# Regrouped attention-weighting matmuls on the tensor engine, with later PSUM evacuation and a new spread of the row-maximum units over the steps

A Trainium2 kernel in raw Bass, reviewed for correctness before it was run.

## The reference

~~~python
import numpy as np
import jax
import jax.numpy as jnp
def _softmax(x, axis=-1):
    return jax.nn.softmax(x, axis=axis)
def _gelu(x):
    return jax.nn.gelu(x, approximate=True)
def _silu(x):
    return jax.nn.silu(x)
def _sigmoid(x):
    return jax.nn.sigmoid(x)
def _layernorm(x, axis=-1, eps=1e-05):
    m = jnp.mean(x, axis=axis, keepdims=True)
    v = jnp.var(x, axis=axis, keepdims=True)
    return (x - m) / jnp.sqrt(v + eps)
def _scatter_add(tgt, idx, src, axis=0):
    return tgt.at[idx].add(src)
def _segment_sum(src, seg, n):
    return jax.ops.segment_sum(src, seg, n)
kernel_name = 'mk_macaron_d1_jaxref_r8_867f2d'
def setup_inputs(seed: int=0):
    np.random.seed(seed)
    _w = jnp.asarray
    def _L0_attn_setup():
        import jax, jax.numpy as jnp
        import numpy as np
        B, L, D = (2, 256, 128)
        H, HD = (16, 64)
        LD = 32
        key = jax.random.key(seed)
        ks = jax.random.split(key, 6)
        s = lambda fan_in: 1.0 / np.sqrt(fan_in)
        x_bld = jax.random.normal(ks[0], (B, L, D), dtype=jnp.float32)
        Wq = jax.random.normal(ks[1], (D, H, HD), dtype=jnp.float32) * s(D)
        Wkv_down = jax.random.normal(ks[2], (D, LD), dtype=jnp.float32) * s(D)
        Wk_up = jax.random.normal(ks[3], (LD, H, HD), dtype=jnp.float32) * s(LD)
        Wv_up = jax.random.normal(ks[4], (LD, H, HD), dtype=jnp.float32) * s(LD)
        Wout = jax.random.normal(ks[5], (H, HD, D), dtype=jnp.float32) * s(H * HD)
        return {'x_bld': x_bld, 'Wq': Wq, 'Wkv_down': Wkv_down, 'Wk_up': Wk_up, 'Wv_up': Wv_up, 'Wout': Wout}
    _L0_attn_in = _L0_attn_setup()
    def _L0_ffn_setup():
        import jax, jax.numpy as jnp
        import numpy as np
        INT4_QMAX = 7.0
        def simulate_quantize_int4(w):
            scale = jnp.max(jnp.abs(w)) / INT4_QMAX
            q = jnp.clip(jnp.round(w / scale), -8.0, 7.0)
            return q * scale
        key = jax.random.key(seed)
        k_x, k_w, k_bias, k_a, k_b = jax.random.split(key, 5)
        d_in, features, rank = (128, 128, 16)
        x = jax.random.normal(k_x, (4, 1024, d_in), dtype=jnp.float32)
        kernel = jax.random.normal(k_w, (d_in, features), dtype=jnp.float32)
        bias = jax.random.normal(k_bias, (features,), dtype=jnp.float32)
        a = jax.random.normal(k_a, (d_in, rank), dtype=jnp.float32) * (1.0 / np.sqrt(d_in))
        b = jax.random.normal(k_b, (rank, features), dtype=jnp.float32) * 0.01
        return {'x': x, 'kernel': kernel, 'bias': bias, 'a': a, 'b': b}
    _L0_ffn_in = _L0_ffn_setup()
    _d = {'L0_attn_x_bld': _L0_attn_in['x_bld'], 'L0_attn_Wq': _L0_attn_in['Wq'], 'L0_attn_Wkv_down': _L0_attn_in['Wkv_down'], 'L0_attn_Wk_up': _L0_attn_in['Wk_up'], 'L0_attn_Wv_up': _L0_attn_in['Wv_up'], 'L0_attn_Wout': _L0_attn_in['Wout'], 'L0_ffn_kernel': _L0_ffn_in['kernel'], 'L0_ffn_bias': _L0_ffn_in['bias'], 'L0_ffn_a': _L0_ffn_in['a'], 'L0_ffn_b': _L0_ffn_in['b']}
    _x0 = _d['L0_attn_x_bld']
    _d['L0_attn_x_bld'] = jax.random.normal(jax.random.fold_in(jax.random.key(seed), 1), (16, 512, 128), dtype=_x0.dtype)
    del _x0
    return _d
def reference(L0_attn_x_bld, L0_attn_Wq, L0_attn_Wkv_down, L0_attn_Wk_up, L0_attn_Wv_up, L0_attn_Wout, L0_ffn_kernel, L0_ffn_bias, L0_ffn_a, L0_ffn_b):
    def _L0_attn_ref(x_bld, Wq, Wkv_down, Wk_up, Wv_up, Wout):
        import jax, jax.numpy as jnp
        import numpy as np
        B, L, D = (2, 256, 128)
        H, HD = (16, 64)
        LD = 32
        q_blhd = jnp.einsum('bld,dhk->blhk', x_bld, Wq)
        latent_bll = jnp.einsum('bld,dc->blc', x_bld, Wkv_down)
        k_blhd = jnp.einsum('blc,chk->blhk', latent_bll, Wk_up)
        v_blhd = jnp.einsum('blc,chk->blhk', latent_bll, Wv_up)
        attn = jnp.einsum('bqhd,bkhd->bhqk', q_blhd, k_blhd) / jnp.sqrt(jnp.asarray(HD, dtype=x_bld.dtype))
        l = x_bld.shape[1]
        mask = (jnp.arange(l)[None, :] <= jnp.arange(l)[:, None])[None, None]
        neg_inf = jnp.finfo(attn.dtype).min
        attn = jax.nn.softmax(jnp.where(mask, attn, neg_inf), axis=-1)
        y_blhd = jnp.einsum('bhqk,bkhd->bqhd', attn, v_blhd)
        return jnp.einsum('bqhd,hdo->bqo', y_blhd, Wout)
    def _L0_ffn_ref(x, kernel, bias, a, b):
        import jax, jax.numpy as jnp
        import numpy as np
        INT4_QMAX = 7.0
        def simulate_quantize_int4(w):
            scale = jnp.max(jnp.abs(w)) / INT4_QMAX
            q = jnp.clip(jnp.round(w / scale), -8.0, 7.0)
            return q * scale
        w = simulate_quantize_int4(kernel)
        y = jnp.einsum('bsd,df->bsf', x, w) + bias
        lora = jnp.einsum('bsr,rf->bsf', jnp.einsum('bsd,dr->bsr', x, a), b)
        return y + lora
    x = L0_attn_x_bld
    x = x + 0.5 * _L0_ffn_ref(_layernorm(x, axis=-1), L0_ffn_kernel, L0_ffn_bias, L0_ffn_a, L0_ffn_b)
    x = x + _L0_attn_ref(_layernorm(x, axis=-1), L0_attn_Wq, L0_attn_Wkv_down, L0_attn_Wk_up, L0_attn_Wv_up, L0_attn_Wout)
    x = x + 0.5 * _L0_ffn_ref(_layernorm(x, axis=-1), L0_ffn_kernel, L0_ffn_bias, L0_ffn_a, L0_ffn_b)
    return x
_drawn_inputs = setup_inputs
def setup_inputs(seed=0):
    import zlib
    import numpy as np
    out = dict(_drawn_inputs(seed))
    spreads = {}
    factors = {'L0_ffn_a': 8.0, 'L0_ffn_b': 8.0}
    for name, (base, spread) in spreads.items():
        noise = np.random.default_rng([zlib.crc32(name.encode()), seed]).standard_normal(out[name].shape)
        drawn = base * np.exp(spread * noise) if base else spread * noise
        out[name] = jnp.asarray(drawn.astype(out[name].dtype))
    for name, factor in factors.items():
        out[name] = (out[name] * factor).astype(out[name].dtype)
    return out
~~~

## The kernel before

This version passed the check below.

Parts that the change does not touch are left out, as marked.

~~~python
from contextlib import ExitStack
import concourse.bass as bass
from concourse import mybir
F32 = mybir.dt.float32
F32R = mybir.dt.float32r
ALU = mybir.AluOpType
ACT = mybir.ActivationFunctionType
AX = mybir.AxisListType
P = 128
B, L, D = 16, 512, 128
H, HD, LD = 16, 64, 32
RANK = 16
TT = L // P
HG = P // LD
G = H // HG
EPS = 1e-5
QMAX = 7.0
MASKED = -3.0e38
ROUND = 1.5 * 2.0 ** 23
KS = 3 * LD
KM = KS + 1
F_UNITS = 9
HALF = H // 2
RING = 3
MAX_TILES = HALF * TT
A_DELAY = 6
A_ORDER = ([(0, i) for i in range(MAX_TILES)] + [(1, i) for i in range(A_DELAY)] + [(0, None)]
           + [(1, i) for i in range(A_DELAY, MAX_TILES)] + [(1, None)])
A_UNITS = len(A_ORDER)
A_TURNS = A_UNITS // RING
MAX_T = [A_ORDER.index((half, None)) for half in range(2)]
T_UNITS = 3
STEPS = G * TT
SHARED = [L // (L - P * j) for j in range(TT)]
SHARED = [n - n % 2 if n > 1 else 1 for n in SHARED]
GROUP_SCORES = sum(HG // n for n in SHARED)
SCORES = G * GROUP_SCORES
DMA = 16
Q_DMAS = 3 * HG
def wait_batch(eng, sem, t, off, per, k):
    if isinstance(t, int):
        if t * per + off * per + k > 0:
            eng.wait_ge(sem, t * per + off * per + k)
    else:
        eng.wait_ge(sem, t * per + (off * per + k))
def nth(par):
    return DMA // 2, DMA - DMA // 2 * par
A_SHARE = [0, 4, 3, 2, 2, 3, 6, 7, 4, 5, 5, 6, 5, 4, 5, 4]
assert sum(A_SHARE) == A_UNITS - 1 and len(A_SHARE) == STEPS
def units_of(s):
    first = sum(A_SHARE[:s])
    return list(range(first, first + A_SHARE[s]))
def score_unit(s, e):
    g, j = divmod(s, TT)
    return g * GROUP_SCORES + sum(HG // n for n in SHARED[:j]) + e // SHARED[j]
FRONT_AT = [1, 2, 5, 6, 8, 9, 11, 13, 14]
TAIL_AT = [7, 10, 12]
LAG = 2
BUFS = 4
def macaron_block(nc, x, wq, wkv_down, wk_up, wv_up, wout, ffn_w, ffn_bias, ffn_a, ffn_b, out):
    ctx = ExitStack()
    with ctx:
        def sb(name, shape, dt=F32):
            return ctx.enter_context(nc.sbuf_tensor(name, shape, dt))
        def sem(name):
            return ctx.enter_context(nc.semaphore(name))
        x_tiles = x.rearrange("b (i p) d -> b p i d", p=P)
        out_tiles = out.rearrange("b (i p) d -> b p i d", p=P)
        wq_in = sb("wq_in", [P, H * HD])
        wk_in = sb("wk_in", [LD, H * HD])
        wv_in = sb("wv_in", [LD, H * HD])
        wout_in = sb("wout_in", [P, H // 2, D])
        wkv3 = sb("wkv3", [P, 3, LD])
        ffn_in = sb("ffn_in", [P, D])
        a_in = sb("a_in", [P, RANK])
        b_in = sb("b_in", [RANK, D])
        half_bias = sb("half_bias", [P, D])
        identity = sb("identity", [P, P])
        ones = sb("ones", [P, P])
        neg_half = sb("neg_half", [P, TT])
        group_ones = sb("group_ones", [P, G, LD])
        corner = sb("corner", [P, L])
        wq_t = sb("wq_t", [P, H // 2, D])
        wk_t = sb("wk_t", [P, H // 2, LD])
        wv_t = sb("wv_t", [P, H // 2, LD])
        a_t = sb("a_t", [RANK, P])
        w_query = sb("w_query", [P, H // 2, 2, LD])
        w_out = sb("w_out", [P, G, D])
        w_ffn = sb("w_ffn", [P, D])
        absmax = sb("absmax", [P, 4])
        quant = sb("quant", [P, 2, D])
        x_in = sb("x_in", [P, 2, TT, D])
        xb = sb("xb", [P, TT, D])
        x1 = sb("x1", [P, 2, TT, D])
        x1_back = sb("x1_back", [P, TT, D])
        x2 = sb("x2", [P, TT, D])
        x2b = sb("x2b", [P, TT, D])
        x3 = sb("x3", [P, TT, D])
        f_stats = sb("f_stats", [P, 2, TT, 6])
        f_mv = sb("f_mv", [P, 2, TT, 2])
        f_var = sb("f_var", [P, 2, TT])
        f_rstd = sb("f_rstd", [P, 2, TT])
        f_shift = sb("f_shift", [P, 2, TT])
        t_stats = sb("t_stats", [P, TT, 6])
        t_mv = sb("t_mv", [P, TT, 2])
# ... lines 106 to 126 left out
        banks = [ctx.enter_context(nc.psum_tensor(f"bank{i}", [P, L], F32)) for i in range(8)]
# ... lines 128 to 155 left out
        exp_done = sem("exp_done")
        p_ready = sem("p_ready")
        pv_done = sem("pv_done")
        y_full = sem("y_full")
        y_free = sem("y_free")
# ... lines 161 to 172 left out
        waits_passed = sem("waits_passed")
        def wait_batch_alone(eng, sem, t, off, per, k):
            wait_batch(eng, sem, t, off, per, k)
            eng.sem_inc(waits_passed, 1)
        def stages(t):
            known = isinstance(t, int)
            return [not known or 0 <= t + off < B for off in (0, 1, 2, -1)]
        def is_first(t):
            return isinstance(t, int) and t == -2
        def front_bank(t, u):
            own = (score0, score1, y_bank, den_bank)
            return own[u - 3] if is_first(t) and 3 <= u < 3 + G else aux
        LOOP_FROM, LOOP_TO = 2, B - 4
        def rounds(eng, one_round):
# ... lines 187 to 195 left out
        def _(sp):
# ... lines 197 to 210 left out
            def one_round(t, par):
                attend, top, prep, end = stages(t)
                def place_max(half):
                    wait_batch_alone(sp, a_free[MAX_T[half] % RING], t, 1 - half, A_TURNS, MAX_T[half] // RING + 1)
                    dst = q_stack[(1 + half + par) % 2][KS:KM, half * HALF:(half + 1) * HALF, :]
                    sp.dma_start(dst.rearrange("o h (i q) -> o (h i) q", q=P).bitcast(F32),
                                 max_t[half][:].bitcast(F32)).then_inc(max_landed[half], DMA)
                if attend:
                    place_max(1)
                if top:
                    wait_batch_alone(sp, f_free, t, 1, F_UNITS, 9)
                    wait_batch_alone(sp, pv_done, t, -1, STEPS, STEPS)
                    sp.dma_start(lat[1 - par][:], lat_staged[:]).then_inc(lat_landed, DMA)
                if end:
                    wait_batch_alone(sp, x1_saved[1 - par], t, -1, *nth(1 - par))
                    wait_batch_alone(sp, t_free, t, -2, T_UNITS, 1)
# ... lines 227 to 245 left out
                if top:
                    place_max(0)
                if end:
                    wait_batch_alone(sp, t_free, t, -1, T_UNITS, 3)
                    sp.dma_start(out_tiles[t - 1], x3[:]).then_inc(out_stored, DMA)
# ... lines 251 to 260 left out
        def _(pool):
# ... lines 262 to 275 left out
            def one_round(t, par):
                attend, top, prep, end = stages(t)
                def scale_and_bias(moments, per, off, mv, var, rstd, shift, chain, links, done):
                    wait_batch_alone(pool, moments, t, off, per, per)
                    nc.gpsimd.tensor_scalar(var, mv[:, :, 1], EPS, None, ALU.add).then_inc(chain, 1)
                    nc.gpsimd.tensor_scalar(shift[:, 0], mv[:, :, 0], -1.0, None, ALU.mult).then_inc(chain, 1)
                    wait_batch(pool, chain, t, off, links, links - 1)
                    nc.gpsimd.tensor_tensor(rstd, var, neg_half[:], ALU.pow).then_inc(chain, 1)
                    wait_batch(pool, chain, t, off, links, links)
                    nc.gpsimd.tensor_tensor(shift[:, 1], shift[:, 0], rstd, ALU.mult).then_inc(done, 1)
                def scale_y(g):
# ... lines 287 to 289 left out
                    nc.gpsimd.tensor_tensor(y_norm[:, g, :], y_sb[:, g, :], y_norm[:, g, :], ALU.mult).then_inc(y_normed, 1)
                for s in range(STEPS):
                    if prep and s == 0:
                        wait_batch_alone(pool, f_moments, t, 2, 2, 1)
# ... lines 294 to 299 left out
                    if prep and s == FRONT_AT[1] + 2:
                        wait_batch(pool, f_normed, t, 1, 2, 2)
                        scale_and_bias(f_moments, 2, 2, f_mv[:, 1], f_var[:, 1], f_rstd[:, 1], f_shift,
                                       f_pool, 4, f_rstd_made)
                    if end and s == LAG + 3:
                        scale_y(0)
                        scale_y(1)
                    if end and s == LAG + 4:
                        scale_y(2)
                        scale_y(3)
                    if end and s == TAIL_AT[0] + 2:
                        wait_batch(pool, t_normed, t, -2, 1, 1)
                        scale_and_bias(t_moments, 1, -1, t_mv, t_var[:], t_rstd[:], t_shift, t_pool, 3, t_rstd_made)
                    if attend:
                        n = min(P, L)
                        wait_batch_alone(pool, exp_done, t, 0, SCORES, score_unit(s, HG - 1) + 1)
                        diag = probs[s % BUFS][:, :, 0:n]
                        nc.gpsimd.affine_select(out=diag, in_=diag, compare_op=ALU.is_ge, fill=0.0, base=0,
                                                pattern=[[0, HG], [1, n]], channel_multiplier=-1).then_inc(p_ready, 1)
                    if end and s == TAIL_AT[1]:
                        wait_batch(pool, t_free, t, -1, T_UNITS, 1)
                        nc.gpsimd.tensor_tensor(x2b[:], x2[:], half_bias[:, None, :].broadcast_to([P, TT, D]),
                                                ALU.add).then_inc(x2b_made, 1)
            rounds(pool, one_round)
        @block.scalar
        def _(act):
            def one_round(t, par):
                attend, top, prep, end = stages(t)
                def read_max(half):
                    v = MAX_T[half]
                    wait_batch(act, a_full, t, 1 - half, A_UNITS, v + 1)
                    wait_batch(act, max_landed[half], t, 1 - half, DMA, 0)
                    nc.scalar.activation(max_t[half][:], ring[v % RING][0:MAX_TILES, 0:P], ACT.Copy,
                                         scale=-1.0).then_inc(a_free[v % RING], 1)
                def exp(s, e):
                    n, heads = L - P * (s % TT), SHARED[s % TT]
                    if e % heads:
                        return
                    u = score_unit(s, e)
                    wait_batch(act, s_full, t, 0, SCORES, u + 1)
                    if e == 0:
                        wait_batch(act, pv_done, t, 0, STEPS, s - BUFS + 1)
                    nc.scalar.activation(probs[s % BUFS][:, e:e + heads, 0:n],
                                         scores[u % 2][:, 0:heads * n].rearrange("p (e q) -> p e q", e=heads),
                                         ACT.Exp).then_inc(exp_done, 1)
                def read_y(off, g):
                    wait_batch(act, y_full, t, off, G, g + 1)
                    wait_batch(act, y_normed, t, off - 1, G, g + 1)
                    nc.scalar.activation(y_sb[:, g, :], y_bank[:], ACT.Copy).then_inc(y_free, 1)
                def normalise(dst, src, rstd, shift, tiles):
                    for i in tiles:
                        last = nc.scalar.activation(dst[:, i, :], src[:, i, :], ACT.Identity, bias=shift[:, 1, i:i + 1],
                                                    scale=rstd[:, i:i + 1])
                    return last
                for s in range(STEPS):
                    if attend:
                        exp(s, 0)
                    if prep and s == FRONT_AT[2]:
                        wait_batch(act, f_full, t, 2, F_UNITS, 1)
                        wait_batch(act, f_rstd_made, t, 2, 2, 2)
                        normalise(xn, x1[:, par], f_rstd[:, 1], f_shift, range(TT // 2))
                    if end and s == TAIL_AT[1]:
                        wait_batch(act, t_rstd_made, t, -1, 1, 1)
                        normalise(xn3, x2, t_rstd, t_shift, range(TT // 2))
                    if s == LAG and end:
                        wait_batch(act, pv_done, t, -1, STEPS, STEPS)
                        nc.scalar.activation(den[:], den_bank[:], ACT.Copy).then_inc(den_free, 1)
                    if s == 1 and attend:
                        read_max(1)
                    if top and s and MAX_T[0] in units_of(s - 1):
                        read_max(0)
                    if attend:
                        exp(s, 1)
                    if end and s - 1 == TAIL_AT[1]:
                        wait_batch(act, t_full, t, -1, T_UNITS, 2)
                        nc.scalar.activation(xn3_t[:], aux[:], ACT.Copy).then_inc(t_free, 1)
                    if prep and s - 1 in FRONT_AT:
                        u = FRONT_AT.index(s - 1)
                        wait_batch(act, f_full, t, 2, F_UNITS, u + 1)
                        if u in (0, 2):
                            nc.scalar.activation(xn_t[:], front_bank(t, u)[:], ACT.Copy).then_inc(f_free, 1)
                        elif 3 <= u < 3 + G:
                            wait_batch(act, q_stacked[(u - 3) // 2], t, 2, Q_DMAS * DMA, 0)
                            nc.scalar.activation(q_high[:, u - 3, :], front_bank(t, u)[:], ACT.Copy).then_inc(qh_made, 1)
                        elif u == 3 + G:
                            wait_batch(act, keys_landed, t, 2, DMA, 0)
                            nc.scalar.activation(keys_staged[:], front_bank(t, u)[0:KS, :], ACT.Copy).then_inc(kh_made, 1)
                        elif u == 4 + G:
                            wait_batch(act, lat_landed, t, 2, DMA, 0)
                            nc.scalar.activation(lat_staged[:].rearrange("p i c -> p (i c)"), front_bank(t, u)[:, 0:TT * LD],
                                                 ACT.Copy).then_inc(f_free, 1)
                    if prep and s == FRONT_AT[2]:
                        normalise(xn, x1[:, par], f_rstd[:, 1], f_shift, range(TT // 2, TT)).then_inc(f_normed, 1)
                    if end and s == TAIL_AT[1]:
                        normalise(xn3, x2, t_rstd, t_shift, range(TT // 2, TT)).then_inc(t_normed, 1)
                    if attend:
                        exp(s, 2)
                    if s == LAG - 1 and end:
                        read_y(-1, G - 1)
                    if s >= LAG and (s - LAG + 1) % TT == 0 and attend:
                        read_y(0, (s - LAG) // TT)
                    if attend:
                        exp(s, 3)
            rounds(act, one_round)
        @block.tensor
        def _(pe):
            pe.wait_ge(ffn_loaded, 4 * DMA)
            pe.wait_ge(const_made, 9 + G)
            nc.tensor.transpose(score0[0:RANK, 0:P], a_in[:], identity[:])
            pe.wait_ge(w_dve, 2)
            nc.tensor.transpose(score1[0:1, 0:P], absmax[:, 0:1], identity[:]).then_inc(w_pe, 1)
            pe.wait_ge(w_loaded, 7 * DMA)
            for j in range(H // 2):
                nc.tensor.transpose(ring[j // 4][:, (j % 4) * P:(j % 4 + 1) * P], wq_in[:, j * P:(j + 1) * P], identity[:])
                nc.tensor.transpose(ring[2][:, j * LD:(j + 1) * LD], wk_in[:, j * P:(j + 1) * P], identity[0:LD, 0:LD])
                last = nc.tensor.transpose(aux[:, j * LD:(j + 1) * LD], wv_in[:, j * P:(j + 1) * P], identity[0:LD, 0:LD])
            last.then_inc(w_pe, 1)
            pe.wait_ge(w_dve, 3)
            nc.tensor.matmul(score0[:, 0:D], a_t[:], b_in[:], start=True, stop=True)
            nc.tensor.matmul(score1[:, 0:1], ones[0:1, :], absmax[0:1, 2:3], start=True, stop=True).then_inc(w_pe, 1)
            pe.wait_ge(w_dve, 4)
            for odd, (q_bank, o_bank) in enumerate(((ring[0], y_bank), (ring[1], den_bank))):
                rows = slice(odd * HD, (odd + 1) * HD)
                for j in range(H // 2):
                    e, g = (2 * j + odd) % HG, (2 * j + odd) // HG
                    nc.tensor.matmul(q_bank[:, j * LD:(j + 1) * LD], wq_t[rows, j, :], wk_t[rows, j, :],
                                     start=True, stop=True)
                    last = nc.tensor.matmul(o_bank[e * LD:(e + 1) * LD, g * D:(g + 1) * D], wv_t[rows, j, :],
                                            wout_in[rows, j, :], start=True, stop=True)
            last.then_inc(w_pe, 1)
            pe.wait_ge(w_dve, 5)
            def one_round(t, par):
                attend, top, prep, end = stages(t)
                def score(s, e):
                    g, j = divmod(s, TT)
                    n, heads = L - P * j, SHARED[j]
                    if e % heads:
                        return
                    u = score_unit(s, e)
                    if e == 0 and j == 0 and g % 2 == 0:
                        wait_batch(pe, max_landed[g // 2], t, 0, DMA, DMA)
                    wait_batch(pe, exp_done, t, 0, SCORES, u - 1)
                    for i in range(heads):
                        last = nc.tensor.matmul(scores[u % 2][:, i * n:(i + 1) * n], keys[par][:, j * P:(j + 1) * P],
                                                q_stack[par][:, g * HG + e + i, j * P:L], start=True, stop=True)
                    last.then_inc(s_full, 1)
                def weigh_latents(off, s):
                    g, j = divmod(s, TT)
                    wait_batch(pe, p_ready, t, off, STEPS, s + 1)
                    if s == 0:
                        wait_batch(pe, lat_landed, t, off, DMA, DMA)
                    if j == 0:
                        wait_batch(pe, y_free, t, off, G, g)
                    for e in range(HG):
                        last = nc.tensor.matmul(y_bank[e * LD:(e + 1) * LD, j * P:L], lat[(par + off) % 2][:, j, :],
                                         probs[s % BUFS][:, e, 0:L - P * j], start=(j == 0), stop=(j == TT - 1))
                    if j == TT - 1:
                        last.then_inc(y_full, 1)
                def weigh_ones(off, s):
                    g, j = divmod(s, TT)
                    if s == 0:
                        wait_batch(pe, den_free, t, off, 1, 0)
                    for e in range(HG):
                        last = nc.tensor.matmul(den_bank[e * LD:(e + 1) * LD, j * P:L], group_ones[:, g, :],
                                                probs[s % BUFS][:, e, 0:L - P * j], start=(s == 0), stop=(s == STEPS - 1))
                    last.then_inc(pv_done, 1)
                def max_unit(v):
                    half, i = A_ORDER[v]
                    off, bank = 1, ring[v % RING]
                    if v == MAX_T[1]:
                        off = 0
                    wait_batch(pe, a_free[v % RING], t, off, A_TURNS, v // RING)
                    if i is None:
                        for w in (v - 1, v - 2) if half else ():
                            wait_batch(pe, a_free[w % RING], t, off, A_TURNS, w // RING + 1)
                        nc.tensor.transpose(bank[0:MAX_TILES, 0:P], maxima[:, half * MAX_TILES:(half + 1) * MAX_TILES],
                                            identity[:]).then_inc(a_full, 1)
                        return
                    if i == 0:
                        wait_batch(pe, q_stacked[half], t, 1, Q_DMAS * DMA, Q_DMAS * DMA)
                        if half == 0:
                            wait_batch(pe, keys_landed, t, 1, DMA, DMA)
                    h, j = half * HALF + i // TT, i % TT
                    nc.tensor.matmul(bank[:, 0:P * (j + 1)], q_stack[1 - par][0:KS, h, j * P:(j + 1) * P],
                                     keys[1 - par][0:KS, 0:P * (j + 1)], start=True, stop=True).then_inc(a_full, 1)
                def front_unit(u):
                    bank = front_bank(t, u)
                    if is_first(t) and 3 <= u <= 3 + G:
                        pe.wait_ge(w_dve, 6)
                        pe.wait_ge(f_free, 3)
                    else:
                        wait_batch(pe, f_free, t, 2, F_UNITS, u)
                    turns = sum(s <= FRONT_AT[u] for s in TAIL_AT)
                    if end:
                        wait_batch(pe, t_free, t, -1, T_UNITS, turns)
                    if u in (0, 2):
                        wait_batch(pe, f_normed, t, 2, 2, 1 + u // 2)
                        for i in range(TT):
                            last = nc.tensor.transpose(bank[:, i * P:(i + 1) * P], xn[:, i, :], identity[:])
                    elif u == 1:
                        for i in range(TT):
                            last = nc.tensor.matmul(bank[:, i * D:(i + 1) * D], xn_t[:, i * P:(i + 1) * P], w_ffn[:],
                                                    start=True, stop=True)
                    elif u < 7:
                        w = w_query[:, 2 * (u - 3):2 * (u - 2)].rearrange("p j e c -> p (j e c)")
                        last = nc.tensor.matmul(bank[:], w, xn_t[:], start=True, stop=True)
                    elif u == 7:
                        last = nc.tensor.matmul(bank[0:KS, :], wkv3[:].rearrange("p r c -> p (r c)"), xn_t[:],
                                                start=True, stop=True)
                    else:
                        for i in range(TT):
                            last = nc.tensor.matmul(bank[:, i * LD:(i + 1) * LD], xn_t[:, i * P:(i + 1) * P],
                                                    wkv3[:, 0, :], start=True, stop=True)
                    last.then_inc(f_full, 1)
                def tail_waits(u):
                    wait_batch(pe, t_free, t, -1, T_UNITS, u)
                    if prep:
                        turns = sum(s < TAIL_AT[u] for s in FRONT_AT)
                        wait_batch(pe, f_free, t, 2, F_UNITS, turns)
                    elif u == 0:
                        pe.wait_ge(f_free, F_UNITS * B)
                def project_out(i):
                    if i == 0:
                        tail_waits(0)
                        wait_batch(pe, y_normed, t, -1, G, G)
                    for g in range(G):
                        last = nc.tensor.matmul(aux[:, i * D:(i + 1) * D], y_norm[:, g, i * P:(i + 1) * P],
                                                w_out[:, g, :], start=(g == 0), stop=(g == G - 1))
                    if i == TT - 1:
                        last.then_inc(t_full, 1)
                def tail_unit(u):
                    tail_waits(u)
                    if u == 1:
                        wait_batch(pe, t_normed, t, -1, 1, 1)
                        for i in range(TT):
                            last = nc.tensor.transpose(aux[:, i * P:(i + 1) * P], xn3[:, i, :], identity[:])
                    else:
                        for i in range(TT):
                            last = nc.tensor.matmul(aux[:, i * D:(i + 1) * D], xn3_t[:, i * P:(i + 1) * P], w_ffn[:],
                                                    start=True, stop=True)
                    last.then_inc(t_full, 1)
                for s in range(STEPS):
                    tiles = units_of(s) if top else []
                    slots = 6 + (TT if s == TAIL_AT[0] else 0)
                    def max_units(slot):
                        for n, v in enumerate(tiles):
                            if n * slots // len(tiles) == slot:
                                max_unit(v)
                    off, back = (0, s - LAG) if s >= LAG else (-1, s - LAG + STEPS)
                    weigh = attend if s >= LAG else end
                    if attend:
                        score(s, 0)
                    max_units(0)
                    if attend:
                        score(s, 1)
                    max_units(1)
                    if weigh:
                        weigh_latents(off, back)
                        weigh_ones(off, back)
                    max_units(2)
                    if attend:
                        score(s, 2)
                    max_units(3)
                    max_units(4)
                    if attend:
                        score(s, 3)
                        if s == 0:
                            max_unit(MAX_T[1])
                    max_units(5)
                    if end and s in TAIL_AT[1:]:
                        tail_unit(TAIL_AT.index(s))
                    if s == TAIL_AT[0]:
                        for i in range(TT):
                            if end:
                                project_out(i)
                            max_units(6 + i)
                    if prep and s in FRONT_AT:
                        front_unit(FRONT_AT.index(s))
            rounds(pe, one_round)
        @block.vector
        def _(dve):
            nc.vector.memset(keys[0][KS:KM, :].bitcast(F32), 1.0).then_inc(const_made, 1)
            nc.vector.memset(keys[1][KS:KM, :].bitcast(F32), 1.0).then_inc(const_made, 1)
            dve.wait_ge(ffn_loaded, 4 * DMA)
            nc.vector.tensor_scalar(half_bias[:], half_bias[:], 0.5, None, ALU.mult).then_inc(w_dve, 1)
            nc.vector.tensor_reduce(absmax[:, 0:1], ffn_in[:], AX.X, ALU.max, apply_absolute_value=True).then_inc(w_dve, 1)
            dve.wait_ge(x_loaded[0], DMA)
            for i in range(TT):
                last = nc.vector.bn_stats(f_stats[:, 0, i, :], x_in[:, 0, i, :])
            last.then_inc(f_dve, 1)
            dve.wait_ge(f_dve, 1)
            for i in range(TT):
                last = nc.vector.bn_aggr(f_mv[:, 0, i, :], f_stats[:, 0, i, :])
            last.then_inc(f_moments, 1)
            chain = [0]
            def link(ins):
                chain[0] += 1
                ins.then_inc(w_chain, 1)
                dve.wait_ge(w_chain, chain[0])
            dve.wait_ge(w_pe, 1)
            nc.vector.tensor_copy(a_t[:], score0[0:RANK, 0:P])
            link(nc.vector.tensor_reduce(absmax[0:1, 1:2], score1[0:1, 0:P], AX.X, ALU.max))
            nc.vector.tensor_scalar(absmax[0:1, 2:3], absmax[0:1, 1:2], 1.0 / QMAX, None, ALU.mult).then_inc(w_dve, 1)
            dve.wait_ge(w_pe, 2)
            for i in range(2):
                nc.vector.tensor_copy(wq_t[:, i * 4:(i + 1) * 4, :].rearrange("p j d -> p (j d)"), ring[i][:])
            nc.vector.tensor_copy(wk_t[:].rearrange("p j c -> p (j c)"), ring[2][:, 0:H // 2 * LD])
            nc.vector.tensor_copy(wv_t[:].rearrange("p j c -> p (j c)"), aux[:, 0:H // 2 * LD]).then_inc(w_dve, 1)
            dve.wait_ge(w_pe, 3)
            link(nc.vector.tensor_copy(absmax[:, 3:4], score1[:, 0:1]))
            link(nc.vector.reciprocal(absmax[:, 1:2], absmax[:, 3:4]))
            link(nc.vector.tensor_scalar(quant[:, 0], ffn_in[:], absmax[:, 1:2], ROUND, ALU.mult, ALU.add))
            link(nc.vector.tensor_scalar(quant[:, 1], quant[:, 0], -ROUND, QMAX, ALU.add, ALU.min))
            link(nc.vector.tensor_scalar(quant[:, 0], quant[:, 1], -QMAX - 1.0, absmax[:, 3:4], ALU.max, ALU.mult))
            link(nc.vector.tensor_tensor(quant[:, 1], score0[:, 0:D], quant[:, 0], ALU.add))
            nc.vector.tensor_scalar(w_ffn[:], quant[:, 1], 0.5, None, ALU.mult).then_inc(w_dve, 1)
            dve.wait_ge(f_rstd_made, 1)
            for i in range(TT):
                last = nc.vector.tensor_scalar(xn[:, i, :], x_in[:, 0, i, :], f_mv[:, 0, i, 0:1], f_rstd[:, 0, i:i + 1],
                                               ALU.subtract, ALU.mult)
            last.then_inc(f_normed, 1)
            dve.wait_ge(w_pe, 4)
            for odd, (q_bank, o_bank) in enumerate(((ring[0], y_bank), (ring[1], den_bank))):
                last = nc.vector.tensor_scalar(w_query[:, :, odd, :],
                                               q_bank[:, 0:H // 2 * LD].rearrange("p (j c) -> p j c", c=LD),
                                               HD ** -0.5, None, ALU.mult)
                for e in (odd, odd + 2):
# ... lines 627 to 629 left out
            def one_round(t, par):
                attend, top, prep, end = stages(t)
                def statistics(src, stats, chain):
                    for i in range(TT):
                        last = nc.vector.bn_stats(stats[:, i, :], src[:, i, :])
                    last.then_inc(chain, 1)
                def moments(stats, mv, chain, per, k, off, done):
                    wait_batch_alone(dve, chain, t, off, per, k)
                    for i in range(TT):
                        last = nc.vector.bn_aggr(mv[:, i, :], stats[:, i, :])
# ... lines 640 to 656 left out
                def spread(g):
                    if g == 0:
                        wait_batch_alone(dve, den_made, t, -1, TT + G, TT)
                    nc.vector.stream_shuffle(y_norm[:, g, :], den_inv[:], [g] * LD).then_inc(den_made, 1)
                for s in range(STEPS):
                    tiles = units_of(s) if top else []
                    for v in tiles[:1]:
                        max_unit(v)
# ... lines 665 to 675 left out
                    if prep and s == FRONT_AT[1] + 1:
# ... lines 677 to 679 left out
                        nc.vector.tensor_tensor(x1[:, par].rearrange("p i d -> p (i d)"), aux[:],
                                                xb[:].rearrange("p i d -> p (i d)"), ALU.add).then_inc(f_free, 1)
                    if end:
                        if s == LAG:
                            invert(0)
                        elif s == LAG + 2:
                            invert(3)
                        elif s == LAG + 3:
                            spread(2)
                        elif s == TAIL_AT[0] + 1:
                            wait_batch(dve, t_full, t, -1, T_UNITS, 1)
                            wait_batch(dve, x1_loaded, t, -1, DMA, DMA)
                            nc.vector.tensor_tensor(x2[:].rearrange("p i d -> p (i d)"), aux[:],
                                                    x1_back[:].rearrange("p i d -> p (i d)"), ALU.add).then_inc(t_free, 1)
                        elif s == TAIL_AT[2] + 1:
                            wait_batch(dve, t_full, t, -1, T_UNITS, 3)
                            wait_batch(dve, x2b_made, t, -1, 1, 1)
# ... lines 697 to 711 left out
                    if prep and s == FRONT_AT[1] + 1:
                        wait_batch(dve, f_free, t, 2, F_UNITS, 2)
                        statistics(x1[:, par], f_stats[:, 1], f_dve)
                    if end and s == TAIL_AT[0] + 1:
                        wait_batch(dve, t_free, t, -1, T_UNITS, 1)
                        statistics(x2, t_stats, t_dve)
                    if end and s == LAG + 2:
                        spread(0)
                    if end and s == LAG + 3:
                        spread(3)
                    for v in tiles[2:3]:
                        max_unit(v)
                    if prep and s == FRONT_AT[1] + 1:
                        moments(f_stats[:, 1], f_mv[:, 1], f_dve, 2, 2, 2, f_moments)
                    if end and s == TAIL_AT[0] + 1:
                        moments(t_stats, t_mv, t_dve, 1, 1, -1, t_moments)
                    if end and s == LAG:
                        invert(1)
                    if end and s == LAG + 2:
                        spread(1)
                    for v in tiles[3:4]:
                        max_unit(v)
                    if end and s == LAG + 1:
                        invert(2)
                    for v in tiles[4:]:
                        max_unit(v)
            rounds(dve, one_round)
_INS = ['L0_attn_x_bld', 'L0_attn_Wq', 'L0_attn_Wkv_down', 'L0_attn_Wk_up', 'L0_attn_Wv_up', 'L0_attn_Wout',
        'L0_ffn_kernel', 'L0_ffn_bias', 'L0_ffn_a', 'L0_ffn_b']
_OUTS = [((16, 512, 128), 'float32')]
def kernel(**inputs):
# ... lines 743 to 748 left out
    for name in _INS:
        a = _np.ascontiguousarray(inputs[name])
        arrays[f"in_{name}_dram"] = a
        args.append(nc.dram_tensor(f"in_{name}_dram", a.shape, _mybir.dt.from_np(a.dtype), kind="ExternalInput").ap())
    for i, (shape, dtype) in enumerate(_OUTS):
        dt = _mybir.dt.from_np(_np.dtype(dtype))
        args.append(nc.dram_tensor(f"out_{i}_dram", shape, dt, kind="ExternalOutput").ap())
# ... lines 756 to 760 left out
~~~

## The change

The change weighs attention probabilities two steps at a time, so the tensor engine runs `weigh_latents` and `weigh_ones` in longer runs; the two `weigh_ones` of a `weigh_pair` share a stationary operand. At a group turn, the ones of the next step run while ScalarE empties `y_bank`. The `y_bank` reads on ScalarE move to where the new order fills the bank, and `pv_done` moves to whichever of a step's two matmul sets comes last. `A_SHARE` is levelled to fit the new rhythm.

~~~diff
--- before.py
+++ after.py
@@ -44,9 +44,9 @@
     else:
         eng.wait_ge(sem, t * per + (off * per + k))
 def nth(par):
     return DMA // 2, DMA - DMA // 2 * par
-A_SHARE = [0, 4, 3, 2, 2, 3, 6, 7, 4, 5, 5, 6, 5, 4, 5, 4]
+A_SHARE = [0, 4, 4, 4, 5, 4, 5, 4, 6, 4, 5, 3, 5, 4, 5, 3]
 assert sum(A_SHARE) == A_UNITS - 1 and len(A_SHARE) == STEPS
 def units_of(s):
     first = sum(A_SHARE[:s])
     return list(range(first, first + A_SHARE[s]))
@@ -363,12 +363,15 @@
                         normalise(xn3, x2, t_rstd, t_shift, range(TT // 2))
                     if s == LAG and end:
                         wait_batch(act, pv_done, t, -1, STEPS, STEPS)
                         nc.scalar.activation(den[:], den_bank[:], ACT.Copy).then_inc(den_free, 1)
+                        read_y(-1, G - 1)
                     if s == 1 and attend:
                         read_max(1)
                     if top and s and MAX_T[0] in units_of(s - 1):
                         read_max(0)
+                    if s >= TT + 2 and s % TT == 2 and attend:
+                        read_y(0, (s - TT) // TT)
                     if attend:
                         exp(s, 1)
                     if end and s - 1 == TAIL_AT[1]:
                         wait_batch(act, t_full, t, -1, T_UNITS, 2)
@@ -393,12 +396,8 @@
                     if end and s == TAIL_AT[1]:
                         normalise(xn3, x2, t_rstd, t_shift, range(TT // 2, TT)).then_inc(t_normed, 1)
                     if attend:
                         exp(s, 2)
-                    if s == LAG - 1 and end:
-                        read_y(-1, G - 1)
-                    if s >= LAG and (s - LAG + 1) % TT == 0 and attend:
-                        read_y(0, (s - LAG) // TT)
                     if attend:
                         exp(s, 3)
             rounds(act, one_round)
         @block.tensor
@@ -454,16 +453,20 @@
                         last = nc.tensor.matmul(y_bank[e * LD:(e + 1) * LD, j * P:L], lat[(par + off) % 2][:, j, :],
                                          probs[s % BUFS][:, e, 0:L - P * j], start=(j == 0), stop=(j == TT - 1))
                     if j == TT - 1:
                         last.then_inc(y_full, 1)
+                    elif j == 0:
+                        last.then_inc(pv_done, 1)
                 def weigh_ones(off, s):
                     g, j = divmod(s, TT)
+                    wait_batch(pe, p_ready, t, off, STEPS, s + 1)
                     if s == 0:
                         wait_batch(pe, den_free, t, off, 1, 0)
                     for e in range(HG):
                         last = nc.tensor.matmul(den_bank[e * LD:(e + 1) * LD, j * P:L], group_ones[:, g, :],
                                                 probs[s % BUFS][:, e, 0:L - P * j], start=(s == 0), stop=(s == STEPS - 1))
-                    last.then_inc(pv_done, 1)
+                    if j:
+                        last.then_inc(pv_done, 1)
                 def max_unit(v):
                     half, i = A_ORDER[v]
                     off, bank = 1, ring[v % RING]
                     if v == MAX_T[1]:
@@ -537,26 +540,40 @@
                         for i in range(TT):
                             last = nc.tensor.matmul(aux[:, i * D:(i + 1) * D], xn3_t[:, i * P:(i + 1) * P], w_ffn[:],
                                                     start=True, stop=True)
                     last.then_inc(t_full, 1)
+                def weigh_pair(off, s):
+                    weigh_latents(off, s)
+                    weigh_latents(off, s + 1)
+                    weigh_ones(off, s)
+                    weigh_ones(off, s + 1)
+                def weigh_turn(s):
+                    weigh_latents(0, s)
+                    weigh_ones(0, s)
+                    weigh_ones(0, s + 1)
+                    weigh_latents(0, s + 1)
                 for s in range(STEPS):
                     tiles = units_of(s) if top else []
                     slots = 6 + (TT if s == TAIL_AT[0] else 0)
                     def max_units(slot):
                         for n, v in enumerate(tiles):
                             if n * slots // len(tiles) == slot:
                                 max_unit(v)
-                    off, back = (0, s - LAG) if s >= LAG else (-1, s - LAG + STEPS)
-                    weigh = attend if s >= LAG else end
+                    if s == LAG and end:
+                        weigh_latents(-1, STEPS - 1)
+                        weigh_ones(-1, STEPS - 1)
                     if attend:
                         score(s, 0)
                     max_units(0)
                     if attend:
                         score(s, 1)
                     max_units(1)
-                    if weigh:
-                        weigh_latents(off, back)
-                        weigh_ones(off, back)
+                    if s == 0 and end:
+                        weigh_pair(-1, STEPS - 3)
+                    elif s >= 4 and s % TT == 0 and attend:
+                        weigh_pair(0, s - 3)
+                    elif s >= 4 and s % TT == 2 and attend:
+                        weigh_turn(s - 3)
                     max_units(2)
                     if attend:
                         score(s, 2)
                     max_units(3)
@@ -565,8 +582,11 @@
                         score(s, 3)
                         if s == 0:
                             max_unit(MAX_T[1])
                     max_units(5)
+                    if s == LAG and attend:
+                        weigh_ones(0, 0)
+                        weigh_latents(0, 0)
                     if end and s in TAIL_AT[1:]:
                         tail_unit(TAIL_AT.index(s))
                     if s == TAIL_AT[0]:
                         for i in range(TT):
~~~

## The check

The check is the build for the chip, then a run in the instruction-level simulator with its race detector on. The run must end, and the outputs must be finite and agree with the reference within bounds. The ways it can end:

A. it passes
B. a data race: two accesses to the same memory (SBUF, PSUM or DRAM) that nothing orders, a PSUM bank conflict among them
C. a semaphore race: a wait that different increments can meet, or an increment or clear that is not ordered with a wait and can change what the wait sees
D. deadlock or hang: instructions wait on each other for ever, whether the build finds the cycle, the simulator stops, or the run times out
E. NaN or inf turns up in an output or on the way
F. wrong values: finite, but they differ from the reference by more than the check allows
G. a read of memory that was never written or still holds another tile's data, or an access out of bounds
H. the build refuses the kernel: no space, an operand or instruction that the hardware rules do not allow, or a check of the builder such as low-precision accumulation
I. the chip stops the program with an error

## The review, before the run

**Coverage.** In one batch the PE weighs step 0 at the end of s=2, then 1,2 at s=4, 3,4 at s=6, 5,6 at s=8, 7,8 at s=10, 9,10 at s=12 and 11,12 at s=14. Steps 13,14 follow at the next round's s=0 and step 15 at its s=2. Each step appears once, in ascending order for both accumulators. So `start=(j == 0)` and `start=(s == 0)` still come first in their groups. Round 0 (no `end`) and round 16 (no `attend`) take the right branches.

**`pv_done`.** Steps with j=0 increment on the latents, the other twelve on the ones, so 16 per batch.
- The j=0 steps (0, 4, 8, 12) always run ones before latents.
- The other steps run latents before ones.
- The count therefore still means that both readers of `probs` are done, and it rises in step order on one engine.

**`probs` reuse.** `exp(s, 0)` needs step s-4. For s=0 that is 12 (PE s=14 of the previous round), for s=1 13 (PE s=0), for s=3 15 (start of s=2). For s=4 it is 0 (end of s=2), for s=5 1 (s=4) and for s=7 3 (s=6). Each comes before any PE wait that needs the exp. For example, `score(8,1)` is unit 23 and needs exp unit 21, step 7, which needs step 3 from s=6.

**`y_bank`.** In `weigh_turn(3)`, `y_full` comes from latents 3, and latents 4 waits for `y_free`. ScalarE's `read_y(0, 0)` at s=6 stands behind only `exp(6,0)`, whose score the PE issued before the turn. It also needs `y_normed` from Pool s=5, fed by DVE s=4. No cycle. s=10 and s=14 behave alike. Group 3 is read at s=2 after step 15, and latents 0 waits for that read.

**`den_bank`.** The copy waits for all 16 `pv_done`; ones 0 waits for `den_free`. Ones may now precede latents, and the added `p_ready` wait covers that.

**`lat`.** The DMA into `lat[1 - par]` waits for 16 `pv_done` of batch t-1. Step 15 increments on its ones, after its latents.

**`A_SHARE`.** The sum is 65. Unit 38 falls in s=9 (36–39), so `read_max(0)` runs at s=10, ahead of `read_y(0,1)`. PE unit 41 sits in slot 1 of s=10, ahead of `weigh_turn(7)`, and waits for that read. The reverse ScalarE order would lock; this one does not. DVE and ScalarE increments of `a_free[2]` stay serialised through the PE waits on units 35, 38 and 41.

**Step 7.** Four tiles over ten slots fall in slots 0, 2, 5 and 7, so unit 29 follows two `project_out` calls. `project_out(0)` needs the fourth `f_free`. The DVE code that can give it stands before `tiles[2:3]`, and units 26–28 are issued before the projection. After `tiles[3:4]` DVE has nothing at s=7 that the PE waits for.

**`den` overwrite.** ScalarE has passed `y_normed` for batch t-2 in the previous round. Those scales followed all inverts through `den_made`, so overwriting `den` is safe.

**Numerics and operands.** Shapes, slices, dtypes and accumulation order are unchanged. No matmul gains a second increment, and no removed name (`off`, `back`, `weigh`) is still used.

**Least trust.** `read_y(-1, G - 1)` now follows the `den` copy. Before, `den_free` also implied that `y_sb[:, 3]` was written. The first lines of `scale_y` are not shown. If they wait only on `den_made`, Pool's read of `y_sb[:, 3]` is unordered. The rest of the code waits per resource, and three omitted lines leave room for a `y_free` wait, so that wait is likely there.

Chances: A 0.86, B 0.05, C 0.01, D 0.04, E 0.005, F 0.015, G 0.005, H 0.01, I 0.005.

Forecast: A

## The result

The version passed the check. It also gave the right result on a Trainium2 chip.

## An earlier try

An earlier version of this change deadlocked:

~~~text
DeadlockException: Deadlock detected!
simulate(): machine quiescent with 40 timeline(s) still parked — deadlock:
  core 0 I-1667: parked on SemWait { wait: SyncWait { sync_type: semaphore, id: 131, ant_name: Some("s_full"), wait_mode: sem_ge_imm, wait_value: Some(33), wait_reg: None }, receive_overhead_ns: 4 }
  core 0 I-185: parked on SemWait { wait: SyncWait { sync_type: semaphore, id: 128, ant_name: Some("a_free2"), wait_mode: sem_ge_imm, wait_value: Some(35), wait_reg: None }, receive_overhead_ns: 0 }
  core 0 I-3697: parked on DeviceAcquire { device: Engine { engine: PE, component: WAIT_STAGE }, role: OTHER, parts: DeviceParts { mask: 65535, mode: 0 } }
  core 0 I-3697: parked on SemWait { wait: SyncWait { sync_type: semaphore, id: 128, ant_name: Some("a_free2"), wait_mode: sem_ge_imm, wait_value: Some(35), wait_reg: None }, receive_overhead_ns: 29 }
  core 0 I-3699: parked on DeviceAcquire { device: Engine { engine: PE, component: WAIT_STAGE }, role: OTHER, parts: DeviceParts { mask: 65535, mode: 0 } }
  core 0 I-3701: parked on DeviceAcquire { device: Engine { engine: PE, component: WAIT_STAGE }, role: OTHER, parts: DeviceParts { mask: 65535, mode: 0 } }
[cut]
~~~

From that version to this one:

~~~diff
--- before.py
+++ after.py
@@ -39,19 +39,19 @@
 Q_DMAS = 3 * HG
 def wait_batch(eng, sem, t, off, per, k):
     if isinstance(t, int):
         if t * per + off * per + k > 0:
             eng.wait_ge(sem, t * per + off * per + k)
     else:
         eng.wait_ge(sem, t * per + (off * per + k))
 def nth(par):
     return DMA // 2, DMA - DMA // 2 * par
-A_SHARE = [0, 4, 4, 4, 5, 3, 5, 3, 6, 3, 6, 4, 6, 4, 5, 3]
+A_SHARE = [0, 4, 4, 4, 5, 4, 5, 4, 6, 4, 5, 3, 5, 4, 5, 3]
 assert sum(A_SHARE) == A_UNITS - 1 and len(A_SHARE) == STEPS
 def units_of(s):
     first = sum(A_SHARE[:s])
     return list(range(first, first + A_SHARE[s]))
 def score_unit(s, e):
     g, j = divmod(s, TT)
     return g * GROUP_SCORES + sum(HG // n for n in SHARED[:j]) + e // SHARED[j]
 FRONT_AT = [1, 2, 5, 6, 8, 9, 11, 13, 14]
 TAIL_AT = [7, 10, 12]
@@ -359,24 +359,24 @@
                         wait_batch(act, f_rstd_made, t, 2, 2, 2)
                         normalise(xn, x1[:, par], f_rstd[:, 1], f_shift, range(TT // 2))
                     if end and s == TAIL_AT[1]:
                         wait_batch(act, t_rstd_made, t, -1, 1, 1)
                         normalise(xn3, x2, t_rstd, t_shift, range(TT // 2))
                     if s == LAG and end:
                         wait_batch(act, pv_done, t, -1, STEPS, STEPS)
                         nc.scalar.activation(den[:], den_bank[:], ACT.Copy).then_inc(den_free, 1)
                         read_y(-1, G - 1)
-                    if s >= TT + 2 and s % TT == 2 and attend:
-                        read_y(0, (s - TT) // TT)
                     if s == 1 and attend:
                         read_max(1)
                     if top and s and MAX_T[0] in units_of(s - 1):
                         read_max(0)
+                    if s >= TT + 2 and s % TT == 2 and attend:
+                        read_y(0, (s - TT) // TT)
                     if attend:
                         exp(s, 1)
                     if end and s - 1 == TAIL_AT[1]:
                         wait_batch(act, t_full, t, -1, T_UNITS, 2)
                         nc.scalar.activation(xn3_t[:], aux[:], ACT.Copy).then_inc(t_free, 1)
                     if prep and s - 1 in FRONT_AT:
                         u = FRONT_AT.index(s - 1)
                         wait_batch(act, f_full, t, 2, F_UNITS, u + 1)
                         if u in (0, 2):
~~~

## Which parts matter

Each of these was run through the same check:

- the change without its part at lines 48 to 48 (from `A_SHARE = [0, 4, 3, 2, 2, 3, 6, 7, 4, 5, 5, 6, 5, 4, 5, 4]`) of the kernel before: passed the check
- the change without its part at lines 397 to 460 (from `if s == LAG - 1 and end:`) of the kernel before: failed with a data race ("RaceCondition: Single-core race (core 0) / READ(probs0) without proper synchronization with prior op WRITE(probs0) which is Pool instruction #34, but this READ is only synchronized with Pool instructions through #32. / Prior Instruction I-736 :  PL TensorScalarAffineSelect out=[dt.float32@probs0_set:[[2048, 128], [512, 4], [1, 128]]] in=[R[Pool_zero], dt.float32@probs0_set:[[2048, 128], [512, 4], [1, 128]]] base=0 pattern=[[0, 4], [1, 128]] channel_multiplier=-1 compare_op=AluOpType.is_ge fill_value=nan  update:S[p_ready]++1")
- the change without its part at lines 465 to 465 (from `last.then_inc(pv_done, 1)`) of the kernel before: failed with a data race ("RaceCondition: Single-core race (core 0) / WRITE(lat0) without proper synchronization with prior op READ(lat0) which is PE instruction #459, but this WRITE is only synchronized with PE instructions through #444. The current op is SDMA packets on HWDGE queue of SP (qSPDynamicHW) engines 0,1,2,3,4,5,6,7,8,9,10,11,12,13,14,15 (#99 on engine 0). / Prior Instruction I-3887 :  PE Matmult out=[dt.float32@bank6_set+49536:[[512, 32], [1, 128]]] in=[dt.float32@probs3_set+1536:[[2048, 128], [1, 128]], dt.float32@lat0_set+96:[[128, 128], [1, 32]]] start_tensor_calc=")

## Why

The reorder moves three things that used to follow from program order. Two now have their own lines, which the runs shown test; the third rests on the order of ScalarE's reads and on `A_SHARE`, and an earlier try shows it.

**Probabilities read by the ones first.** Step 0 at `s == LAG`, and steps 4, 8 and 12 in `weigh_turn`, now run `weigh_ones` before `weigh_latents`. Formerly the `p_ready` wait in `weigh_latents` covered both. The added `wait_batch(pe, p_ready, t, off, STEPS, s + 1)` in `weigh_ones` replaces that cover. The run without lines 397 to 460 lost this wait and raced. The tool named an unordered `READ(probs0)` against Pool's `affine_select`, and those four steps all use `probs[0]`. That part also held the early-`read_y` removal and the `elif j == 0` increment, so the run says nothing about those two.

**`pv_done`.** It must mean that both readers of a step are finished. The latents come last where j is 0 and the ones elsewhere, so `elif j == 0:` and `if j:` split the increment: 4 + 12 = 16 per batch, in step order. With the ones incrementing at every step, a batch gives 20. Counting the first batch in PE order, steps 0 to 11 then give 15, and ones 12 makes 16, before latents 12 to 15. SP's wait before the DMA into `lat[1 - par]` passes too early. That run failed on `WRITE(lat0)` against a PE read. The read's operands, `probs3_set+1536` and `lat0_set+96`, decode to e = 3, j = 3, which fits step 15.

**The cycle over `a_free[2]`.** `MAX_T[0]` is unit 38, on ring bank 2. Unit 41 uses that bank next and waits for `read_max(0)`.
- Earlier try: units 37 to 42 fall in step 10, so the PE reaches unit 41 in slot 4, ahead of `score(11, 0)`. ScalarE reaches `exp(11, 0)` at the top of step 11, ahead of `read_max(0)`. The PE waits for `read_max(0)` and ScalarE waits for `score(11, 0)`. At t = 0 the values are 22 + 13 = 35 on `a_free[2]` and 32 + 1 = 33 on `s_full`, which are the values printed.
- Now: step 9 holds units 36 to 39, so `read_max(0)` runs in step 10. Unit 41 is in slot 1 of step 10, behind `score(10, 0)`, so `exp(10, 0)` is not held up.
- Unit 41 also stands ahead of `weigh_turn(7)`, which gives the `y_full` that `read_y(0, 1)` needs. With `read_y` ahead of `read_max(0)`, as in the earlier try, the new table would lock too (not run). By this count, making only one of the two changes to the earlier try would still lock.
- The old `A_SHARE` under the new code passed. It puts 38 in step 10 and 41 first in step 11, in slot 0, behind `score(11, 0)`. The new table is therefore not needed for correctness.

**Banks.** `weigh_latents` at j = 0 waits on `y_free`, and `weigh_ones` at step 0 waits on `den_free`. The `den` copy waits for all 16 `pv_done`. Each accumulator still receives its steps in ascending order with unchanged `start` flags, so the sums keep their order. Each e writes its own 32 partitions. The Trainium skill's page "PSUM — Partial Sum Buffer" says the accumulation bits are cleared per bank and 32-partition quadrant, so starting one e leaves the others alone.

**Not settled.** The first lines of `scale_y` are left out. The pass shows no race on `y_sb[:, 3]`, but not which line orders Pool's read after the later `read_y(-1, G - 1)`. No run left out only the `elif j == 0` increment, or only the early-`read_y` removal.

## On a chip

The Trainium skill's page "PSUM — Partial Sum Buffer" says the hardware neither arbitrates nor stalls when two engines meet in one bank and quadrant, so a simulator pass leaves open whether real timing meets an ordering that the simulator does not model. In the weighing code, `y_free`, `den_free`, `y_full` and `pv_done` keep ScalarE and the PE apart on `y_bank` and `den_bank`. The right result reported from a Trainium2 chip agrees with that.

## The review in hindsight

The forecast was right. The deciding step was "Unit 38 falls in s=9 (36–39), so `read_max(0)` runs at s=10, ahead of `read_y(0,1)`", together with placing unit 41 in slot 1 ahead of `weigh_turn(7)`. That is the same pair of units on which the earlier try deadlocked, and the review reached it by counting. Its remark "The reverse ScalarE order would lock; this one does not" agrees with the code.

The `pv_done` paragraph named the property that the run without line 465 breaks. The `p_ready` sentence named the wait whose loss raced.

One gap is real. "s=10 and s=14 behave alike" skips `normalise(xn3, x2, t_rstd, t_shift, range(TT // 2))`, which stands ahead of `read_max(0)` and `read_y` at s=10 and waits on `t_rstd_made`. That wait is met by Pool at s=9 and DVE at s=8, so the conclusion holds, but the review did not close it. The doubt about `scale_y` was fairly stated as resting on left-out lines.

## What to carry to other kernels

When two readers of a buffer change order, look for the wait that only the old first reader carried, and for the completion increment that only the old last reader carried. Here the run without the first raced on `probs0`, and the run with the increment also left on the ones raced on `lat0`. When work units are spread anew over steps, find each unit that waits for another engine's release of its slot. Check that nothing the releasing engine does before that release needs work queued behind the unit, because a change to a table of counts alone can close such a cycle.
